# A change to a kernel

A Trainium2 kernel in raw Bass. Each change is traced through the code before it is run; then its result is given, and at the end why.

## The inputs

From the reference program:

~~~python
kernel_name = 'mk_gnn_preln_d1_gnn_r8_d8cb73'
_drawn_inputs = setup_inputs
def setup_inputs(seed: int=0):
    np.random.seed(seed)
    _w = jnp.asarray
    def _rec_inputs():
        import jax
        import jax.numpy as jnp
        _gk = jax.random.key(seed)
        x = -0.0001006 + 1 * jax.random.normal(jax.random.fold_in(_gk, 1), (12500, 48), jnp.float32)
        src = jax.random.randint(jax.random.fold_in(_gk, 2), (400000,), 0, 12500, jnp.int32)
        dst = jnp.minimum((12500 * jax.random.uniform(jax.random.fold_in(_gk, 3), (400000,)) ** 2.0).astype(jnp.int32), 99999)
        _o = jnp.argsort(dst, stable=True)
        src = src[_o]
        dst = dst[_o]
        edge_attr_32 = 0.000189758 + 1.00013 * jax.random.normal(jax.random.fold_in(_gk, 11), (400000, 32), jnp.float32)
        return (x, src, dst, edge_attr_32)
    x, src, dst, edge_attr_32 = _rec_inputs()
    def _L0_gnn_setup():
        import jax, jax.numpy as jnp
        import numpy as np
        N_NODES = 12500
        key = jax.random.key(seed)
        k1, k2, k3, k4, k5, k6 = jax.random.split(key, 6)
        node_dim, edge_dim, hidden = (48, 32, 128)
        E = 200000
        x = jax.random.normal(k1, (N_NODES, node_dim), dtype=jnp.float32)
        edge_index = jax.random.randint(k2, (2, E), 0, N_NODES, dtype=jnp.int64)
        edge_attr = jax.random.normal(k3, (E, edge_dim), dtype=jnp.float32)
        in_dim = 2 * node_dim + edge_dim
        s1 = 1.0 / np.sqrt(in_dim)
        s2 = 1.0 / np.sqrt(hidden)
        W1 = jax.random.uniform(k4, (in_dim, hidden), minval=-s1, maxval=s1, dtype=jnp.float32)
        b1 = jax.random.uniform(k5, (hidden,), minval=-s1, maxval=s1, dtype=jnp.float32)
        W2 = jax.random.uniform(k6, (hidden, node_dim), minval=-s2, maxval=s2, dtype=jnp.float32)
        b2 = jnp.zeros((node_dim,), dtype=jnp.float32)
        return {'x': x, 'edge_index': edge_index, 'edge_attr': edge_attr, 'W1': W1, 'b1': b1, 'W2': W2, 'b2': b2}
    _L0_gnn_all = _L0_gnn_setup()
    _L0_gnn_in = {k: v for k, v in _L0_gnn_all.items() if k in ('W1', 'b1', 'W2', 'b2')}
    del _L0_gnn_all
    return {'x': x, 'src': src, 'dst': dst, 'edge_attr_32': edge_attr_32, 'L0_gnn_W1': _L0_gnn_in['W1'], 'L0_gnn_b1': _L0_gnn_in['b1'], 'L0_gnn_W2': _L0_gnn_in['W2'], 'L0_gnn_b2': _L0_gnn_in['b2']}
def setup_inputs(seed=0):
    import zlib
    import numpy as np
    out = dict(_drawn_inputs(seed))
    spreads = {'L0_gnn_b2': (0.0, 0.1)}
    factors = {}
    for name, (base, spread) in spreads.items():
        noise = np.random.default_rng([zlib.crc32(name.encode()), seed]).standard_normal(out[name].shape)
        drawn = base * np.exp(spread * noise) if base else spread * noise
        out[name] = jnp.asarray(drawn.astype(out[name].dtype))
    for name, factor in factors.items():
        out[name] = (out[name] * factor).astype(out[name].dtype)
    return out
~~~

## The kernel

This version passes the check below. Parts that the changes do not touch are left out, as marked.

~~~python
from contextlib import ExitStack
import concourse.bass as bass
from concourse import mybir
F32 = mybir.dt.float32
I32 = mybir.dt.int32
F32R = mybir.dt.float32r
ALU = mybir.AluOpType
ACT = mybir.ActivationFunctionType
AX = mybir.AxisListType
ds = bass.ds
P = 128
BANK = 512
TILES = 4
SLOTS = 4
WIN = 48
EPS = 1e-5
PAD_NODE = 64
PERIOD = 16
BLOCKS = 9
RUN_PARTS = (6, 5)
RUN_BLOCKS = (5, 4)
PARTS = sum(RUN_PARTS)
LOW_BITS = 12
SPLIT_BITS = 6
WORD_SHIFT = 12
FIELD_SHIFT = 24
FIELD_MARK = 1 << FIELD_SHIFT + SPLIT_BITS - 1
HT_SLOTS = 4
EARLY = 16
EARLY_A = 32
EARLY_B = 8
EARLY_C = 24
FOLD = 4
LEAD = 4
STEP_TILES = (3, 3)
ROUND = len(STEP_TILES)
IDX_SLOTS = 2 * SLOTS
IDX_AHEAD = 3
ROUND_TILES = sum(STEP_TILES)
LEAD_TILES = LEAD // ROUND * ROUND_TILES
GATHER_TILES = PERIOD // ROUND * ROUND_TILES
CYCLE_TILES = GATHER_TILES + TILES
CYCLES = 58
EXTRA = 14
EXTRA_TILES = EXTRA // ROUND * ROUND_TILES
PAD_TILES = 5
COUNT_PIECES = PERIOD
ALL_TILES = EARLY * TILES + LEAD_TILES + CYCLES * CYCLE_TILES - TILES + EXTRA_TILES
def gnn(nc, x_rows, x_main, x_last, x_t, src_t, src_p, dst_t, dst_n, edge_t, w1, b1, w2, b2, out_t):
    feat, n_nodes = x_t.shape
# ... lines 51 to 59 left out
    fetched = LEAD + cycles * PERIOD + EXTRA
    early_tiles = EARLY * TILES
# ... lines 62 to 64 left out
    words = feat + whole
    runs = TILES * len(RUN_PARTS)
    full = n_nodes // P
    last = n_nodes - full * P
    node_tiles = full + 1
# ... lines 70 to 72 left out
    e_row = 64
# ... lines 74 to 78 left out
    pieces = 5
# ... lines 80 to 82 left out
    assert hidden == P and 0 < last < P and feat == WIN and k_rows <= P
    assert chunks * chunk_tiles == node_tiles and chunk_tiles == 2 * units
    assert n_tiles == ALL_TILES and cycles > EARLY + 5
    assert BLOCKS * PARTS >= node_tiles and RUN_PARTS[0] * words <= BANK and 2 * runs == PERIOD
    assert sum(RUN_BLOCKS) == BLOCKS
    assert PERIOD == 4 * SLOTS and LEAD == SLOTS and early_tiles == EARLY_A + EARLY_B + EARLY_C
    assert rounds * gen_cols * gen_k == n_nodes and front_piece * pieces == front
    a_table = nc.dram_tensor("a_table", [padded, hidden], F32).ap()
    b_table = nc.dram_tensor("b_table", [padded, hidden], F32).ap()
    dst_row = nc.dram_tensor("dst_row", [P, n_tiles], F32).ap()
    key_row = nc.dram_tensor("key_row", [P, p_cols], F32).ap()
    base_row = nc.dram_tensor("base_row", [1, groups], F32).ap()
    ctx = ExitStack()
    with ctx:
        def sb(name, shape, dt=F32):
            return ctx.enter_context(nc.sbuf_tensor(name, shape, dt))
        def sem(name):
            return ctx.enter_context(nc.semaphore(name))
        nodes = sb("nodes", [P, padded])
        src_sb = sb("src_sb", [P, n_tiles], I32)
# ... lines 103 to 118 left out
        early_now = sb("early_now", [P, TILES, feat])
        p_h = sb("p_h", [P, TILES, feat])
        rhs_p = sb("rhs_p", [P, hidden])
        p_b2_deg = sb("p_b2_deg", [P, feat])
        p_deg = sb("p_deg", [P, 1])
        key_sb = sb("key_sb", [P, 3, max(p_cols, chunk_tiles * whole // 2)])
        key_iota = sb("key_iota", [P, BLOCKS])
        part_from = sb("part_from", [P, PARTS + 1])
# ... lines 127 to 134 left out
        ident = sb("ident", [P, P])
# ... lines 136 to 150 left out
        w2_sb, b2_bc = w2_wide[:, 0:feat], b2_wide[:, 0:feat]
# ... lines 152 to 196 left out
        p_above = part((PARTS + 1) * TILES).rearrange("p (j t) -> p j t", t=TILES)
        p_mask = part(PARTS * TILES).rearrange("p (j t) -> p j t", t=TILES)
# ... lines 199 to 206 left out
        ps = ctx.enter_context(nc.psum_tensor("ps", [P, 8, BANK], F32))
# ... lines 208 to 214 left out
        ps_out_p = ps[0:feat, 3, FOLD * WIN:(FOLD + 1) * WIN]
# ... lines 216 to 244 left out
        summed, sums_copied, b2_ready = sem("summed"), sem("sums_copied"), sem("b2_ready")
# ... lines 246 to 250 left out
        key_step, key_stored = sem("key_step"), sem("key_stored")
        hi_ready, lo_ready, wide_zero, w_hi_ready, w_lo_ready = sem("hi_ready"), sem("lo_ready"), sem("wide_zero"), sem("w_hi_ready"), sem("w_lo_ready")
        p_key_in, p_loaded, p_dst_in = sem("p_key_in"), sem("p_loaded"), sem("p_dst_in")
        p_hot_ready, p_above_ready, p_mask_ready = sem("p_hot_ready"), sem("p_above_ready"), sem("p_mask_ready")
        p_picked, p_h_ready, p_lhs_ready = sem("p_picked"), sem("p_h_ready"), sem("p_lhs_ready")
        p_dst_hot, p_dst_hot_t, p_r_ready = sem("p_dst_hot"), sem("p_dst_hot_t"), sem("p_r_ready")
        p_b2_ready, p_copied = sem("p_b2_ready"), sem("p_copied")
# ... lines 258 to 286 left out
        def p_tile(c, it):
            return early_tiles + LEAD_TILES + GATHER_TILES + (c + it) * CYCLE_TILES
# ... lines 289 to 311 left out
        def p_group(c, it):
            return EARLY + LEAD + PERIOD + (c + it) * (PERIOD + 1)
        def place_p(c, it):
            return 2 * c + 1 + 2 * it if c < EARLY else c + EARLY + it
        def place_e(c, it):
            return 2 * c + 2 * it
        def step_summed(c, j, it):
            return (c + it) * PERIOD + j + LEAD - 2
# ... lines 320 to 325 left out
        def _(sp):
# ... lines 327 to 406 left out
            def load_tail(g, tile, z_before):
                if z_before is not None:
                    sp.wait_ge(summed, z_before)
                sp.dma_start(p_dst_bc, dst_flat[:, ds(tile * P, e_cols)].partition_broadcast(WIN)).then_inc(p_dst_in, 16)
                sp.dma_start(p_lhs[feat:e_row, :], edge_t[0:edge_feat // 2, ds(tile * P, e_cols)]).then_inc(p_loaded, 16)
                sp.dma_start(p_lhs[e_row + WIN:P, :], edge_t[edge_feat // 2:edge_feat, ds(tile * P, e_cols)]
                             ).then_inc(p_loaded, 16)
                base = sp.value_load(base_i[0:1, ds(g, 1)], min_val=0, max_val=n_nodes - WIN)
                sp.dma_start(rhs_p[e_row:e_row + WIN, :], a_table[ds(base, WIN), :]).then_inc(p_loaded, 16)
            def cycle(c, it, first=False, final=False, more=True):
                for j in range(PERIOD + EXTRA if final else PERIOD):
                    k = LEAD + c * PERIOD + j
                    if k >= SLOTS:
                        load_edges(k, it, False)
                        load_a(k, it)
                    if final and 0 <= j - 8 - EXTRA < pieces:
                        store_front(j - 8 - EXTRA)
                    if j == 0 and 0 < c <= EARLY:
                        load_tail(c - 1 + it, (c - 1 + it) * TILES, step_summed(c - 1, 7, it) if c > 1 else None)
                    if j == (6 if c <= EARLY else 0) and not first:
                        load_tail(p_group(c - 1, it), p_tile(c - 1, it), step_summed(c, 1, it) if c <= EARLY else step_summed(c - 1, 7, it))
                    if j == PERIOD - 2 and more:
                        load_key(c + 1, it)
            for k in range(len(stores)):
# ... lines 431 to 538 left out
        def _(act):
# ... lines 540 to 547 left out
            def keep_words(c):
                part = slice(c * chunk_tiles, (c + 1) * chunk_tiles)
                act.wait_ge(packed, c + 1)
                nc.scalar.copy(h_tab[:, part, 0:feat], x_sb[:, part, :])
                nc.scalar.copy(h_tab[:, part, feat:words], pack_low[c % 2].rearrange("p (j w) -> p j w", w=whole)
                               ).then_inc(words_kept, 1)
# ... lines 554 to 619 left out
            def copy_sums(k, it, n=FOLD):
                act.wait_ge(summed, it * PERIOD + k + 1)
                nc.scalar.copy(sums[:, 0:n * WIN], ps_sum[:, 0:n * WIN]).then_inc(sums_copied, 1)
            def copy_sums_tail(k, it):
                act.wait_ge(summed, it * PERIOD + k + 1)
                nc.scalar.copy(sums_p[:], ps_sum_p).then_inc(p_copied, 1)
            def pick(r, c, it):
                n, t, q = c + it, r // 2, r % 2
                act.wait_ge(summed, step_summed(c, 2 * r + 2, it))
                act.wait_ge(p_mask_ready, n + 1)
                if q == 0 and (t >= 2 or c):
                    act.wait_ge(p_h_ready, n * TILES + t - 1)
                act.sem_inc(waited)
                for j in range(RUN_PARTS[q]):
                    at_j = RUN_PARTS[0] * q + j
                    m = nc.scalar.activation(p_sel[:, t % 2, :, at_j], ps_run[:, q, j * words:(j + 1) * words], ACT.Copy,
                                             scale=p_mask[:, at_j, t:t + 1])
                m.then_inc(p_picked, 1)
            def keep_tail_h(place, turned):
                act.wait_ge(p_dst_hot_t, place + 1)
                act.wait_ge(summed, turned)
                nc.scalar.copy(p_lhs[0:feat, :], ps_p[0:feat, :]).then_inc(p_lhs_ready, 1)
            def keep_early(c, it):
                if c:
                    act.wait_ge(summed, step_summed(c - 1, PERIOD - 1, it))
                else:
                    act.wait_ge(early_ready, 3)
                nc.scalar.copy(early_now[:], early_h[:, ds(it * TILES + c * TILES, TILES), :]).then_inc(early_kept, 1)
            def rectify_tail(z_made):
                act.wait_ge(summed, z_made)
                nc.scalar.activation(p_b2_deg[e_row:e_row + WIN, :], b2_bc[e_row:e_row + WIN, :], ACT.Copy,
                                     scale=p_deg[e_row:e_row + WIN, :]).then_inc(p_b2_ready, 1)
                nc.scalar.activation(p_r, ps_p.rearrange("p (t h) -> p t h", t=TILES), ACT.Relu).then_inc(p_r_ready, 1)
            def cycle(c, it, first=False, final=False):
                for j in range(PERIOD + EXTRA if final else PERIOD):
                    k = LEAD + c * PERIOD + j
                    if k >= 3:
                        weigh_b2(k - 3, it)
                        rectify(k - 3, it)
                    if k + IDX_AHEAD < fetched:
                        take_idx(k + IDX_AHEAD, it)
                    if j == 1 and not first:
                        pick(runs - 1, c - 1, it)
                    if j % 2 and 1 < j < PERIOD and not final:
                        pick((j - 3) // 2, c, it)
                    if (k - 3) % FOLD == FOLD - 1:
                        copy_sums(k - 3, it)
                    if j == 10 and not first:
                        copy_sums_tail(k - 3, it)
                    if j == 4 and 0 < c <= EARLY:
                        copy_sums_tail(k - 3, it)
                    if j == 0 and 0 < c <= EARLY:
                        keep_tail_h(place_e(c - 1, it), step_summed(c - 1, PERIOD - 1, it))
                    if j == 2 and 0 < c <= EARLY:
                        rectify_tail(step_summed(c, 1, it))
                    if j == 6 and not first:
                        keep_tail_h(place_p(c - 1, it), step_summed(c, 5, it))
                    if first and j == 5:
                        act.wait_ge(early_var, 5)
                        nc.scalar.activation(early_stat[:, 3, held:early_tiles], early_stat[:, 2, held:early_tiles], ACT.Sqrt
                                             ).then_inc(early_std, 1)
                    if c == 1 and j == 13:
                        act.wait_ge(early_ready, 4)
                    if j == 13 and c < EARLY:
                        keep_early(c, it)
                    if j == 8 and not first:
                        rectify_tail(step_summed(c, 7, it))
            keep_words(3)
            keep_words(4)
            act.wait_ge(early_var, 4)
# ... lines 690 to 721 left out
        def _(dve):
# ... lines 723 to 845 left out
            def count_inside(q):
                a, b = q * n_tiles // COUNT_PIECES, (q + 1) * n_tiles // COUNT_PIECES
                rel, inner = dst_rel[:, a:b], inside[:, q % 2, 0:b - a]
                nc.vector.tensor_scalar(inner, rel, 0.0, None, ALU.is_ge).then_inc(inside_step, 1)
                dve.wait_ge(inside_step, 2 * q + 1)
                nc.vector.scalar_tensor_tensor(inner, rel, float(WIN), inner, ALU.is_lt, ALU.mult,
                                               accum_out=counted[:, q:q + 1]).then_inc(inside_step, 1)
# ... lines 853 to 900 left out
            def make_hot(k, it):
                s, u, n = it * PERIOD + k, k % IDX_SLOTS, step_tiles(k)
                if k >= IDX_SLOTS:
                    dve.wait_ge(summed, s - IDX_SLOTS + 1)
                nc.vector.tensor_tensor(
                    onehot[:, u, 0:n, :], iota_ps.unsqueeze(1).to_broadcast([P, n, WIN]),
                    dst_rel[:, ds(tile_of(k, it), n)].unsqueeze(2).to_broadcast([P, n, WIN]),
                    ALU.is_equal).then_inc(hot_ready, 1)
            def make_hot_t(k, it):
                s, g, u = it * PERIOD + k, group_of(k, it), k % SLOTS
                dve.wait_ge(dst_loaded[u], 16 * fills(k, it))
                dve.wait_ge(loaded[u], 32 * fills(k, it))
                if k >= SLOTS:
                    dve.wait_ge(summed, z_summed(k - SLOTS, it) if k >= SLOTS + 3 else 1)
                    dve.wait_ge(b2_ready, s - SLOTS + 1)
                cols = step_tiles(k) * P
                nc.vector.tensor_scalar(lhs[0:WIN, u, 0:cols], dst_bc[u], first_node[:, ds(g, 1)], None,
                                        ALU.is_equal, ALU.add, accum_out=deg[:, u:u + 1]).then_inc(hott_ready, 1)
            def add_z(k, it):
                s, u = it * PERIOD + k, k % SLOTS
                if k < 3:
                    dve.wait_ge(z_lead, k + 1)
                else:
                    dve.wait_ge(summed, z_summed(k, it))
                n = step_tiles(k)
                dve.wait_ge(gathered[u], 16 * n * fills(k, it))
                z = gath[:, u, 0:n, :].rearrange("p t h -> p (t h)")
                nc.vector.tensor_tensor(z, ps_z[:, k % 2, 0:n * P], z, ALU.add).then_inc(z_added, 1)
            def add_out(k, it, after_p=None):
                bases = [dve.value_load(base_i[0:1, ds(group_of(k - 1 + h, it), 1)], min_val=0, max_val=n_nodes - WIN)
                         for h in range(2)]
                if k == fetched - 1:
                    dve.wait_ge(end_folded, 1)
                else:
                    dve.wait_ge(summed, fold_summed(k, it))
                if after_p is not None:
                    dve.wait_ge(p_out_added, after_p + 1)
                for h in range(2):
                    if k > 1 or h:
                        dve.wait_ge(out_added, it * PERIOD + k - 1 + h)
                    c0 = (k - 1 + h) % FOLD * WIN
                    at_out = ps_end if k // FOLD == (fetched - 1) // FOLD else ps_out
                    nc.vector.tensor_tensor(out_sb[:, ds(bases[h], WIN)], at_out[0:feat, c0:c0 + WIN],
                                            out_sb[:, ds(bases[h], WIN)], ALU.add).then_inc(out_added, 1)
            def key_hot(t, c, it):
                n = c + it
                if t == 0:
                    dve.wait_ge(p_key_in, 16 * (n + 1))
                if t >= 2 or c:
                    dve.wait_ge(summed, step_summed(c, 4 * t - 4, it))
                else:
                    dve.wait_ge(h_turned, chunks * units)
                nc.vector.tensor_tensor(
                    p_hot[:, t % 2, :, :], p_key[:, t * P:(t + 1) * P].unsqueeze(1).to_broadcast([P, BLOCKS, P]),
                    key_iota_ps.unsqueeze(2).to_broadcast([P, BLOCKS, P]), ALU.is_equal).then_inc(p_hot_ready, 1)
            def part_masks(c, it):
                n = c + it
                if c:
                    dve.wait_ge(p_mask_ready, n)
                nc.vector.tensor_tensor(
                    p_above, src_sb[:, ds(p_tile(c, it), TILES)].unsqueeze(1).to_broadcast([P, PARTS + 1, TILES]),
                    part_from[:].unsqueeze(2).to_broadcast([P, PARTS + 1, TILES]), ALU.is_ge).then_inc(p_above_ready, 1)
                dve.wait_ge(p_above_ready, n + 1)
                if c:
                    dve.wait_ge(p_picked, n * runs)
                nc.vector.tensor_tensor(p_mask, p_above[:, 0:PARTS, :], p_above[:, 1:PARTS + 1, :], ALU.subtract
                                        ).then_inc(p_mask_ready, 1)
            def sum_picked(t, c, it):
                n = c + it
                dve.wait_ge(p_picked, n * runs + 2 * (t + 1))
                if t == 0 and c:
                    dve.wait_ge(p_unpacked, 2 * n)
                nc.vector.tensor_reduce(p_words[:, t, :], p_sel[:, t % 2, :, :], AX.X, ALU.add
                                        ).then_inc(p_h_ready, 1)
            def unpack_words(c, it):
                n = c + it
                done = 3 * n
                shared, m = p_words_i[:, :, feat:words], feat - whole
                dve.wait_ge(p_h_ready, TILES * (n + 1))
                if c:
                    dve.wait_ge(summed, step_summed(c, 5, it))
                    dve.wait_ge(p_unpacked, 2 * n)
                nc.vector.tensor_scalar(p_low, shared, WORD_SHIFT, (1 << LOW_BITS) - 1, ALU.logical_shift_right,
                                        ALU.bitwise_and).then_inc(unpack_step, 1)
# ... lines 985 to 997 left out
            def dst_hot_tail(tile, sums_before):
                if sums_before is not None:
                    dve.wait_ge(summed, sums_before)
                nc.vector.tensor_tensor(
                    p_onehot, iota_ps.unsqueeze(1).to_broadcast([P, TILES, WIN]),
                    dst_rel[:, ds(tile, TILES)].unsqueeze(2).to_broadcast([P, TILES, WIN]),
                    ALU.is_equal).then_inc(p_dst_hot, 1)
            def dst_hot_t_tail(g, place, z_before):
                dve.wait_ge(p_dst_in, 16 * (place + 1))
                dve.wait_ge(p_loaded, 48 * (place + 1))
                if z_before is not None:
                    dve.wait_ge(summed, z_before)
                    dve.wait_ge(p_b2_ready, place)
                nc.vector.tensor_scalar(p_lhs[e_row:e_row + WIN, :], p_dst_bc, first_node[:, ds(g, 1)], None,
                                        ALU.is_equal, ALU.add, accum_out=p_deg[e_row:e_row + WIN, :]
                                        ).then_inc(p_dst_hot_t, 1)
            def add_out_tail(g, folded, it, k):
                base = dve.value_load(base_i[0:1, ds(g, 1)], min_val=0, max_val=n_nodes - WIN)
                dve.wait_ge(summed, folded)
                dve.wait_ge(out_added, it * PERIOD + k + 1)
                nc.vector.tensor_tensor(out_sb[:, ds(base, WIN)], ps_out_p, out_sb[:, ds(base, WIN)], ALU.add
                                        ).then_inc(p_out_added, 1)
            def cycle(c, it, first=False, final=False, more=True):
                for j in range(PERIOD + EXTRA if final else PERIOD):
                    k = LEAD + c * PERIOD + j
                    if k >= 3:
                        add_z(k - 3, it)
                    if j == 4 and not first:
                        sum_picked(3, c - 1, it)
                        unpack_words(c - 1, it)
                    if j == 5 and not first:
                        dst_hot_t_tail(p_group(c - 1, it), place_p(c - 1, it), step_summed(c, 1, it) if c <= EARLY else step_summed(c - 1, 7, it))
                    if j in (3, 7, 11) and not final:
                        key_hot((j + 1) // 4, c, it)
                    if j in (6, 10, 14) and not final:
                        sum_picked((j - 6) // 4, c, it)
                    if j == 0 and 0 < c <= EARLY:
                        dst_hot_tail((c - 1 + it) * TILES, step_summed(c - 1, 9, it) if c > 1 else None)
                    if j == 6 and not first:
                        dst_hot_tail(p_tile(c - 1, it), step_summed(c, 3, it) if c <= EARLY else step_summed(c - 1, 9, it))
                    if j == PERIOD - 1 and more:
                        key_hot(0, c + 1, it)
                    make_hot(k, it)
                    make_hot_t(k, it)
                    ends_e = 0 < c <= EARLY
                    if k % FOLD == 0 and k >= 2 * FOLD:
                        if k == 2 * FOLD:
                            dve.wait_ge(xt_in, 64)
                        add_out(k - 7, it)
                    if k % FOLD == 1 and k >= 2 * FOLD:
                        after = None
                        if not first and j == 13:
                            after = place_p(c - 1, it)
                        if ends_e and j == 9:
                            after = place_e(c - 1, it)
                        add_out(k - 6, it, after)
                    if j == 12 and not first:
                        add_out_tail(p_group(c - 1, it), step_summed(c, 11, it), it, k - 7)
                    if j == 8 and ends_e:
                        add_out_tail(c - 1 + it, step_summed(c, 7, it), it, k - 7)
                    if j == PERIOD - 1 and c < EARLY:
                        dst_hot_t_tail(c + it, place_e(c, it), None if first else step_summed(c, 7, it))
                    if j == 2 and not final:
                        part_masks(c, it)
                    if first and j == 4:
                        early_stats(4)
                    if first and j == 6:
                        write_last_early()
                    if c == EARLY:
                        count_inside(j)
                    if c == cycles - 2 and j == 0:
                        sum_inside()
                    if final and j == 4:
                        set_flags()
# ... lines 1072 to 1089 left out
            make_hot_t(LEAD - 1, 0)
            dve.wait_ge(words_kept, chunks)
            key_hot(0, 0, 0)
            cycle(0, 0, first=True)
            cycle(1, 0)
            with dve.Fori(0, EARLY - 2) as it:
                cycle(2, it)
# ... lines 1097 to 1101 left out
            cycle(cycles - 1, 0, final=True, more=False)
            for k in range(fetched, fetched + 3):
                add_z(k - 3, 0)
            add_out(fetched - 5, 0)
            add_out(fetched - 3, 0)
            add_out(fetched - 1, 0)
            dve.wait_ge(flag_ready, 1)
            outside = dve.value_load(flag[0:1, 0:1], min_val=0, max_val=n_edges)
            with dve.If(outside > 0):
                dve.wait_ge(iota_ready, 6)
                with dve.Fori(0, true_tiles) as t:
                    dve.wait_ge(g_idx_in, 32 * (t + 1))
                    nc.vector.tensor_scalar(gen_dst[:, 0:1], dst_rel[:, ds(t, 1)], 0.0, None, ALU.is_ge).then_inc(g_step, 1)
                    dve.wait_ge(g_step, 6 * t + 1)
                    nc.vector.scalar_tensor_tensor(gen_dst[:, 1:2], dst_rel[:, ds(t, 1)], float(WIN), gen_dst[:, 0:1],
# ... lines 1117 to 1150 left out
        def _(pe):
# ... lines 1152 to 1194 left out
            def make_sums(k, it):
                s, u = it * PERIOD + k, k % SLOTS
                pe.wait_ge(r_ready, s + 1)
                for t in range(step_tiles(k)):
                    mm = nc.tensor.matmul(ps_sum[:, k % FOLD * WIN:(k % FOLD + 1) * WIN], gath[:, u, t, :], onehot[:, k % IDX_SLOTS, t, :],
                                          start=(t == 0), stop=(t == step_tiles(k) - 1))
                mm.then_inc(summed, 1)
            def fold(k, it, n=FOLD):
                to = ps_end if k == fetched - 1 else ps_out
# ... lines 1204 to 1206 left out
                                      start=False, stop=True)
                if k == fetched - 1:
                    mm.then_inc(end_folded, 1)
            def run_p(r, h, c, it):
                n, t, q = c + it, r // 2, r % 2
                if h == 0 and (r >= 2 or c):
                    pe.wait_ge(p_picked, n * runs + r - 1)
                for i in range(RUN_BLOCKS[0] * h, RUN_BLOCKS[0] + RUN_BLOCKS[1] * h):
                    first, m = i + RUN_PARTS[0] * BLOCKS * q, RUN_PARTS[q]
                    nc.tensor.matmul(
                        ps_run[:, q, 0:m * words].rearrange("p (j w) -> p j w", j=m), p_hot[:, t % 2, i, :],
                        h_tab[:, first:first + BLOCKS * (m - 1) + 1:BLOCKS, :],
                        start=(i == 0), stop=(i == BLOCKS - 1))
            def turn_p(c, it):
                pe.wait_ge(p_unpacked, 2 * (c + it + 1))
                pe.sem_inc(waited)
                for t in range(TILES):
                    nc.tensor.transpose(ps_p[0:feat, t * P:(t + 1) * P], p_h[:, t, :], ident[:])
            def turn_e(c, it):
                pe.wait_ge(early_kept, c + it + 1)
                pe.sem_inc(waited)
                for t in range(TILES):
                    nc.tensor.transpose(ps_p[0:feat, t * P:(t + 1) * P], early_now[:, t, :], ident[:])
            def make_z_tail(place):
                pe.wait_ge(p_lhs_ready, place + 1)
                for t in range(TILES):
                    nc.tensor.matmul(ps_p[:, t * P:(t + 1) * P], p_lhs[:, t * P:(t + 1) * P], rhs_p[:],
                                     start=True, stop=True)
            def make_sums_tail(place):
                pe.wait_ge(p_r_ready, place + 1)
                pe.wait_ge(p_dst_hot, place + 1)
                for t in range(TILES):
                    nc.tensor.matmul(ps_sum_p, p_r[:, t, :], p_onehot[:, t, :], start=(t == 0), stop=(t == TILES - 1))
            def fold_tail(place):
                pe.wait_ge(p_copied, place + 1)
                pe.wait_ge(p_b2_ready, place + 1)
                nc.tensor.matmul(ps_out_p, w2_sb, sums_p[:], start=True, stop=False)
                nc.tensor.matmul(ps_out_p, p_b2_deg[e_row:e_row + WIN, :], ident[e_row:e_row + WIN, e_row:e_row + WIN],
                                 start=False, stop=True)
            def count_all():
                pe.wait_ge(inside_step, 2 * COUNT_PIECES + 1)
                pe.wait_ge(p_picked, items * runs)
                nc.tensor.matmul(ps_cov, covered[:], ones_col[:], start=True, stop=True).then_inc(cov_summed, 1)
            def cycle(c, it, first=False, final=False):
                ends_e = 0 < c <= EARLY
                for j in range(PERIOD + EXTRA if final else PERIOD):
                    k = LEAD + c * PERIOD + j
                    make_z(k - 1, it)
                    if k % FOLD == FOLD - 1:
                        fold(k - FOLD, it)
                    if j == 3 and ends_e:
                        make_sums_tail(place_e(c - 1, it))
                    if j == 5 and not first:
                        turn_p(c - 1, it)
                    if j == 1 and ends_e:
                        make_z_tail(place_e(c - 1, it))
                    if j == 7 and not first:
                        make_z_tail(place_p(c - 1, it))
                    if j == 9 and not first:
                        make_sums_tail(place_p(c - 1, it))
                    if j == PERIOD - 1 and c < EARLY:
                        turn_e(c, it)
                    if j == 11 and not first:
                        fold_tail(place_p(c - 1, it))
                    if j == 7 and ends_e:
                        fold_tail(place_e(c - 1, it))
                    make_sums(k - 3, it)
                    if not final:
                        run_p(j // 2, j % 2, c, it)
                    if final and j == 2:
                        count_all()
            pe.wait_ge(wide_ready, 3)
# ... lines 1279 to 1326 left out
_INS = ["x_rows", "x_main", "x_last", "x_t", "src_t", "src_p", "dst_t", "dst_n", "edge_t", "w1", "b1", "w2", "b2"]
# ... lines 1328 to 1342 left out
def kernel(x, src, dst, edge_attr_32, L0_gnn_W1, L0_gnn_b1, L0_gnn_W2, L0_gnn_b2):
# ... lines 1344 to 1349 left out
    for name, a in zip(_INS, given):
        arrays[f"in_{name}"] = a
        args.append(nc.dram_tensor(f"in_{name}", a.shape, mybir.dt.from_np(a.dtype), kind="ExternalInput").ap())
    out = nc.dram_tensor("out_t", given[3].shape, F32, kind="ExternalOutput").ap()
# ... lines 1354 to 1357 left out
~~~

## The check

Each version is built for the chip and then run in the instruction-level simulator with its race detector on. The run must end, and the outputs must be finite and agree with the reference within bounds. A version can fail by a data race, a semaphore race, a deadlock, NaN or inf, wrong values, a read of memory that it has not written, or a refusal by the build. The simulator fills memory that was never written with NaN and refuses most reads of bytes that still belong to an earlier tile.

## Change 1, to the kernel above

~~~diff
--- before.py
+++ after.py
@@ -15,10 +15,9 @@
 WIN = 48
 EPS = 1e-5
 PAD_NODE = 64
-PERIOD = 16
+PERIOD = 8
 BLOCKS = 9
 RUN_PARTS = (6, 5)
-RUN_BLOCKS = (5, 4)
 PARTS = sum(RUN_PARTS)
 LOW_BITS = 12
 SPLIT_BITS = 6
@@ -40,11 +39,11 @@
 LEAD_TILES = LEAD // ROUND * ROUND_TILES
 GATHER_TILES = PERIOD // ROUND * ROUND_TILES
 CYCLE_TILES = GATHER_TILES + TILES
-CYCLES = 58
-EXTRA = 14
+CYCLES = 108
+EXTRA = 12
 EXTRA_TILES = EXTRA // ROUND * ROUND_TILES
-PAD_TILES = 5
-COUNT_PIECES = PERIOD
+PAD_TILES = 7
+COUNT_PIECES = 2 * PERIOD
 ALL_TILES = EARLY * TILES + LEAD_TILES + CYCLES * CYCLE_TILES - TILES + EXTRA_TILES
 def gnn(nc, x_rows, x_main, x_last, x_t, src_t, src_p, dst_t, dst_n, edge_t, w1, b1, w2, b2, out_t):
     feat, n_nodes = x_t.shape
@@ -83,9 +82,8 @@
     assert hidden == P and 0 < last < P and feat == WIN and k_rows <= P
     assert chunks * chunk_tiles == node_tiles and chunk_tiles == 2 * units
     assert n_tiles == ALL_TILES and cycles > EARLY + 5
-    assert BLOCKS * PARTS >= node_tiles and RUN_PARTS[0] * words <= BANK and 2 * runs == PERIOD
-    assert sum(RUN_BLOCKS) == BLOCKS
-    assert PERIOD == 4 * SLOTS and LEAD == SLOTS and early_tiles == EARLY_A + EARLY_B + EARLY_C
+    assert BLOCKS * PARTS >= node_tiles and RUN_PARTS[0] * words <= BANK and runs == PERIOD
+    assert PERIOD == 2 * SLOTS and LEAD == SLOTS and early_tiles == EARLY_A + EARLY_B + EARLY_C
     assert rounds * gen_cols * gen_k == n_nodes and front_piece * pieces == front
     a_table = nc.dram_tensor("a_table", [padded, hidden], F32).ap()
     b_table = nc.dram_tensor("b_table", [padded, hidden], F32).ap()
@@ -119,7 +117,7 @@
         early_now = sb("early_now", [P, TILES, feat])
         p_h = sb("p_h", [P, TILES, feat])
         rhs_p = sb("rhs_p", [P, hidden])
-        p_b2_deg = sb("p_b2_deg", [P, feat])
+        p_b2_deg = sb("p_b2_deg", [P, 2, feat])
         p_deg = sb("p_deg", [P, 1])
         key_sb = sb("key_sb", [P, 3, max(p_cols, chunk_tiles * whole // 2)])
         key_iota = sb("key_iota", [P, BLOCKS])
@@ -251,7 +249,7 @@
         key_step, key_stored = sem("key_step"), sem("key_stored")
         hi_ready, lo_ready, wide_zero, w_hi_ready, w_lo_ready = sem("hi_ready"), sem("lo_ready"), sem("wide_zero"), sem("w_hi_ready"), sem("w_lo_ready")
         p_key_in, p_loaded, p_dst_in = sem("p_key_in"), sem("p_loaded"), sem("p_dst_in")
-        p_hot_ready, p_above_ready, p_mask_ready = sem("p_hot_ready"), sem("p_above_ready"), sem("p_mask_ready")
+        p_hot_ready, p_run_done, p_above_ready, p_mask_ready = sem("p_hot_ready"), sem("p_run_done"), sem("p_above_ready"), sem("p_mask_ready")
         p_picked, p_h_ready, p_lhs_ready = sem("p_picked"), sem("p_h_ready"), sem("p_lhs_ready")
         p_dst_hot, p_dst_hot_t, p_r_ready = sem("p_dst_hot"), sem("p_dst_hot_t"), sem("p_r_ready")
         p_b2_ready, p_copied = sem("p_b2_ready"), sem("p_copied")
@@ -419,12 +417,13 @@
                     if k >= SLOTS:
                         load_edges(k, it, False)
                         load_a(k, it)
-                    if final and 0 <= j - 8 - EXTRA < pieces:
-                        store_front(j - 8 - EXTRA)
+                    if final and 0 <= j - 2 - EXTRA < pieces:
+                        store_front(j - 2 - EXTRA)
                     if j == 0 and 0 < c <= EARLY:
-                        load_tail(c - 1 + it, (c - 1 + it) * TILES, step_summed(c - 1, 7, it) if c > 1 else None)
-                    if j == (6 if c <= EARLY else 0) and not first:
-                        load_tail(p_group(c - 1, it), p_tile(c - 1, it), step_summed(c, 1, it) if c <= EARLY else step_summed(c - 1, 7, it))
+                        load_tail(c - 1 + it, (c - 1 + it) * TILES, step_summed(c - 1, 6, it) if c > 1 else None)
+                    if j == 4 and not first:
+                        load_tail(p_group(c - 1, it), p_tile(c - 1, it),
+                                  step_summed(c, 2, it) if c <= EARLY else step_summed(c - 1, 6, it))
                     if j == PERIOD - 2 and more:
                         load_key(c + 1, it)
             for k in range(len(stores)):
@@ -625,8 +624,8 @@
                 nc.scalar.copy(sums_p[:], ps_sum_p).then_inc(p_copied, 1)
             def pick(r, c, it):
                 n, t, q = c + it, r // 2, r % 2
-                act.wait_ge(summed, step_summed(c, 2 * r + 2, it))
-                act.wait_ge(p_mask_ready, n + 1)
+                act.wait_ge(p_run_done, n * runs + r + 1)
+                act.wait_ge(p_mask_ready, 2 * n + t // 2 + 1)
                 if q == 0 and (t >= 2 or c):
                     act.wait_ge(p_h_ready, n * TILES + t - 1)
                 act.sem_inc(waited)
@@ -641,13 +640,13 @@
                 nc.scalar.copy(p_lhs[0:feat, :], ps_p[0:feat, :]).then_inc(p_lhs_ready, 1)
             def keep_early(c, it):
                 if c:
-                    act.wait_ge(summed, step_summed(c - 1, PERIOD - 1, it))
+                    act.wait_ge(summed, step_summed(c, 0, it))
                 else:
                     act.wait_ge(early_ready, 3)
                 nc.scalar.copy(early_now[:], early_h[:, ds(it * TILES + c * TILES, TILES), :]).then_inc(early_kept, 1)
-            def rectify_tail(z_made):
+            def rectify_tail(z_made, b):
                 act.wait_ge(summed, z_made)
-                nc.scalar.activation(p_b2_deg[e_row:e_row + WIN, :], b2_bc[e_row:e_row + WIN, :], ACT.Copy,
+                nc.scalar.activation(p_b2_deg[e_row:e_row + WIN, b, :], b2_bc[e_row:e_row + WIN, :], ACT.Copy,
                                      scale=p_deg[e_row:e_row + WIN, :]).then_inc(p_b2_ready, 1)
                 nc.scalar.activation(p_r, ps_p.rearrange("p (t h) -> p t h", t=TILES), ACT.Relu).then_inc(p_r_ready, 1)
             def cycle(c, it, first=False, final=False):
@@ -658,32 +657,30 @@
                         rectify(k - 3, it)
                     if k + IDX_AHEAD < fetched:
                         take_idx(k + IDX_AHEAD, it)
-                    if j == 1 and not first:
+                    if j == 0 and not first:
                         pick(runs - 1, c - 1, it)
-                    if j % 2 and 1 < j < PERIOD and not final:
-                        pick((j - 3) // 2, c, it)
+                    if 0 < j < PERIOD and not final:
+                        pick(j - 1, c, it)
                     if (k - 3) % FOLD == FOLD - 1:
                         copy_sums(k - 3, it)
-                    if j == 10 and not first:
+                    if j == 2 and c >= 2 or j == 6 and 0 < c <= EARLY or j == PERIOD + 2:
                         copy_sums_tail(k - 3, it)
-                    if j == 4 and 0 < c <= EARLY:
-                        copy_sums_tail(k - 3, it)
-                    if j == 0 and 0 < c <= EARLY:
-                        keep_tail_h(place_e(c - 1, it), step_summed(c - 1, PERIOD - 1, it))
-                    if j == 2 and 0 < c <= EARLY:
-                        rectify_tail(step_summed(c, 1, it))
-                    if j == 6 and not first:
-                        keep_tail_h(place_p(c - 1, it), step_summed(c, 5, it))
+                    if j == 1 and 0 < c <= EARLY:
+                        keep_tail_h(place_e(c - 1, it), step_summed(c, 0, it))
+                    if j == 3 and 0 < c <= EARLY:
+                        rectify_tail(step_summed(c, 2, it), 0)
+                    if j == 5 and not first:
+                        keep_tail_h(place_p(c - 1, it), step_summed(c, 4, it))
+                    if j == 7 and not first:
+                        rectify_tail(step_summed(c, 6, it), 1)
                     if first and j == 5:
                         act.wait_ge(early_var, 5)
                         nc.scalar.activation(early_stat[:, 3, held:early_tiles], early_stat[:, 2, held:early_tiles], ACT.Sqrt
                                              ).then_inc(early_std, 1)
-                    if c == 1 and j == 13:
+                    if c == 1 and j == 6:
                         act.wait_ge(early_ready, 4)
-                    if j == 13 and c < EARLY:
+                    if j == 6 and c < EARLY:
                         keep_early(c, it)
-                    if j == 8 and not first:
-                        rectify_tail(step_summed(c, 7, it))
             keep_words(3)
             keep_words(4)
             act.wait_ge(early_var, 4)
@@ -947,24 +944,24 @@
                 if t == 0:
                     dve.wait_ge(p_key_in, 16 * (n + 1))
                 if t >= 2 or c:
-                    dve.wait_ge(summed, step_summed(c, 4 * t - 4, it))
+                    dve.wait_ge(p_run_done, n * runs + 2 * (t - 1))
                 else:
                     dve.wait_ge(h_turned, chunks * units)
                 nc.vector.tensor_tensor(
                     p_hot[:, t % 2, :, :], p_key[:, t * P:(t + 1) * P].unsqueeze(1).to_broadcast([P, BLOCKS, P]),
                     key_iota_ps.unsqueeze(2).to_broadcast([P, BLOCKS, P]), ALU.is_equal).then_inc(p_hot_ready, 1)
-            def part_masks(c, it):
-                n = c + it
+            def part_masks(h, c, it):
+                n, tiles = c + it, slice(2 * h, 2 * h + 2)
                 if c:
-                    dve.wait_ge(p_mask_ready, n)
+                    dve.wait_ge(p_mask_ready, 2 * n + h - 1)
                 nc.vector.tensor_tensor(
-                    p_above, src_sb[:, ds(p_tile(c, it), TILES)].unsqueeze(1).to_broadcast([P, PARTS + 1, TILES]),
-                    part_from[:].unsqueeze(2).to_broadcast([P, PARTS + 1, TILES]), ALU.is_ge).then_inc(p_above_ready, 1)
-                dve.wait_ge(p_above_ready, n + 1)
+                    p_above[:, :, tiles], src_sb[:, ds(p_tile(c, it) + 2 * h, 2)].unsqueeze(1).to_broadcast([P, PARTS + 1, 2]),
+                    part_from[:].unsqueeze(2).to_broadcast([P, PARTS + 1, 2]), ALU.is_ge).then_inc(p_above_ready, 1)
+                dve.wait_ge(p_above_ready, 2 * n + h + 1)
                 if c:
-                    dve.wait_ge(p_picked, n * runs)
-                nc.vector.tensor_tensor(p_mask, p_above[:, 0:PARTS, :], p_above[:, 1:PARTS + 1, :], ALU.subtract
-                                        ).then_inc(p_mask_ready, 1)
+                    dve.wait_ge(p_picked, n * runs - (0 if h else runs // 2))
+                nc.vector.tensor_tensor(p_mask[:, :, tiles], p_above[:, 0:PARTS, tiles], p_above[:, 1:PARTS + 1, tiles],
+                                        ALU.subtract).then_inc(p_mask_ready, 1)
             def sum_picked(t, c, it):
                 n = c + it
                 dve.wait_ge(p_picked, n * runs + 2 * (t + 1))
@@ -978,7 +975,7 @@
                 shared, m = p_words_i[:, :, feat:words], feat - whole
                 dve.wait_ge(p_h_ready, TILES * (n + 1))
                 if c:
-                    dve.wait_ge(summed, step_summed(c, 5, it))
+                    dve.wait_ge(summed, step_summed(c, 4, it))
                     dve.wait_ge(p_unpacked, 2 * n)
                 nc.vector.tensor_scalar(p_low, shared, WORD_SHIFT, (1 << LOW_BITS) - 1, ALU.logical_shift_right,
                                         ALU.bitwise_and).then_inc(unpack_step, 1)
@@ -1022,49 +1019,57 @@
                     k = LEAD + c * PERIOD + j
                     if k >= 3:
                         add_z(k - 3, it)
-                    if j == 4 and not first:
+                    if j == 0 and not first:
+                        sum_picked(2, c - 1, it)
+                    if j == 2 and not first:
                         sum_picked(3, c - 1, it)
                         unpack_words(c - 1, it)
+                    if j in (4, 6) and not final:
+                        sum_picked((j - 4) // 2, c, it)
+                    make_hot(k, it)
+                    make_hot_t(k, it)
+                    if j == 1 and 0 < c <= EARLY:
+                        dst_hot_t_tail(c - 1 + it, place_e(c - 1, it), step_summed(c - 1, 6, it) if c > 1 else None)
+                    if j == 2 and 0 < c <= EARLY:
+                        dst_hot_tail((c - 1 + it) * TILES, step_summed(c, 0, it) if c > 1 else None)
                     if j == 5 and not first:
-                        dst_hot_t_tail(p_group(c - 1, it), place_p(c - 1, it), step_summed(c, 1, it) if c <= EARLY else step_summed(c - 1, 7, it))
-                    if j in (3, 7, 11) and not final:
-                        key_hot((j + 1) // 4, c, it)
-                    if j in (6, 10, 14) and not final:
-                        sum_picked((j - 6) // 4, c, it)
-                    if j == 0 and 0 < c <= EARLY:
-                        dst_hot_tail((c - 1 + it) * TILES, step_summed(c - 1, 9, it) if c > 1 else None)
+                        dst_hot_t_tail(p_group(c - 1, it), place_p(c - 1, it),
+                                       step_summed(c, 2, it) if c <= EARLY else step_summed(c - 1, 6, it))
                     if j == 6 and not first:
-                        dst_hot_tail(p_tile(c - 1, it), step_summed(c, 3, it) if c <= EARLY else step_summed(c - 1, 9, it))
+                        dst_hot_tail(p_tile(c - 1, it), step_summed(c, 4, it) if c <= EARLY else step_summed(c, 0, it))
+                    if j in (1, 3, 5) and not final:
+                        key_hot((j + 1) // 2, c, it)
                     if j == PERIOD - 1 and more:
                         key_hot(0, c + 1, it)
-                    make_hot(k, it)
-                    make_hot_t(k, it)
-                    ends_e = 0 < c <= EARLY
+                        part_masks(0, c + 1, it)
+                    if j == 2 and not final:
+                        part_masks(1, c, it)
+                    ends_e = 1 < c <= EARLY + 1
                     if k % FOLD == 0 and k >= 2 * FOLD:
                         if k == 2 * FOLD:
                             dve.wait_ge(xt_in, 64)
                         add_out(k - 7, it)
                     if k % FOLD == 1 and k >= 2 * FOLD:
                         after = None
-                        if not first and j == 13:
+                        if j == 1 and ends_e:
+                            after = place_e(c - 2, it)
+                        if j == 5 and c >= 2:
+                            after = place_p(c - 2, it)
+                        if j == PERIOD + 5:
                             after = place_p(c - 1, it)
-                        if ends_e and j == 9:
-                            after = place_e(c - 1, it)
                         add_out(k - 6, it, after)
-                    if j == 12 and not first:
+                    if j == 0 and ends_e:
+                        add_out_tail(c - 2 + it, step_summed(c - 1, 7, it), it, k - 7)
+                    if j == 4 and c >= 2:
+                        add_out_tail(p_group(c - 2, it), step_summed(c, 3, it), it, k - 7)
+                    if j == PERIOD + 4:
                         add_out_tail(p_group(c - 1, it), step_summed(c, 11, it), it, k - 7)
-                    if j == 8 and ends_e:
-                        add_out_tail(c - 1 + it, step_summed(c, 7, it), it, k - 7)
-                    if j == PERIOD - 1 and c < EARLY:
-                        dst_hot_t_tail(c + it, place_e(c, it), None if first else step_summed(c, 7, it))
-                    if j == 2 and not final:
-                        part_masks(c, it)
                     if first and j == 4:
                         early_stats(4)
                     if first and j == 6:
                         write_last_early()
-                    if c == EARLY:
-                        count_inside(j)
+                    if EARLY <= c < EARLY + 2:
+                        count_inside(j + PERIOD * (c - EARLY))
                     if c == cycles - 2 and j == 0:
                         sum_inside()
                     if final and j == 4:
@@ -1090,6 +1095,7 @@
             make_hot_t(LEAD - 1, 0)
             dve.wait_ge(words_kept, chunks)
             key_hot(0, 0, 0)
+            part_masks(0, 0, 0)
             cycle(0, 0, first=True)
             cycle(1, 0)
             with dve.Fori(0, EARLY - 2) as it:
@@ -1207,16 +1213,19 @@
                                       start=False, stop=True)
                 if k == fetched - 1:
                     mm.then_inc(end_folded, 1)
-            def run_p(r, h, c, it):
+            def run_p(r, c, it):
                 n, t, q = c + it, r // 2, r % 2
-                if h == 0 and (r >= 2 or c):
+                if q == 0:
+                    pe.wait_ge(p_hot_ready, n * TILES + t + 1)
+                if r >= 2 or c:
                     pe.wait_ge(p_picked, n * runs + r - 1)
-                for i in range(RUN_BLOCKS[0] * h, RUN_BLOCKS[0] + RUN_BLOCKS[1] * h):
+                for i in range(BLOCKS):
                     first, m = i + RUN_PARTS[0] * BLOCKS * q, RUN_PARTS[q]
-                    nc.tensor.matmul(
+                    mm = nc.tensor.matmul(
                         ps_run[:, q, 0:m * words].rearrange("p (j w) -> p j w", j=m), p_hot[:, t % 2, i, :],
                         h_tab[:, first:first + BLOCKS * (m - 1) + 1:BLOCKS, :],
                         start=(i == 0), stop=(i == BLOCKS - 1))
+                mm.then_inc(p_run_done, 1)
             def turn_p(c, it):
                 pe.wait_ge(p_unpacked, 2 * (c + it + 1))
                 pe.sem_inc(waited)
@@ -1237,11 +1246,11 @@
                 pe.wait_ge(p_dst_hot, place + 1)
                 for t in range(TILES):
                     nc.tensor.matmul(ps_sum_p, p_r[:, t, :], p_onehot[:, t, :], start=(t == 0), stop=(t == TILES - 1))
-            def fold_tail(place):
+            def fold_tail(place, b):
                 pe.wait_ge(p_copied, place + 1)
                 pe.wait_ge(p_b2_ready, place + 1)
                 nc.tensor.matmul(ps_out_p, w2_sb, sums_p[:], start=True, stop=False)
-                nc.tensor.matmul(ps_out_p, p_b2_deg[e_row:e_row + WIN, :], ident[e_row:e_row + WIN, e_row:e_row + WIN],
+                nc.tensor.matmul(ps_out_p, p_b2_deg[e_row:e_row + WIN, b, :], ident[e_row:e_row + WIN, e_row:e_row + WIN],
                                  start=False, stop=True)
             def count_all():
                 pe.wait_ge(inside_step, 2 * COUNT_PIECES + 1)
@@ -1254,25 +1263,29 @@
                     make_z(k - 1, it)
                     if k % FOLD == FOLD - 1:
                         fold(k - FOLD, it)
-                    if j == 3 and ends_e:
+                    if j == 0 and c >= 2:
+                        make_sums_tail(place_p(c - 2, it))
+                    if j == PERIOD:
+                        make_sums_tail(place_p(c - 1, it))
+                    if j == 0 and ends_e:
+                        turn_e(c - 1, it)
+                    if j == 2 and ends_e:
+                        make_z_tail(place_e(c - 1, it))
+                    if j == 4 and ends_e:
                         make_sums_tail(place_e(c - 1, it))
-                    if j == 5 and not first:
+                    if j == 4 and not first:
                         turn_p(c - 1, it)
-                    if j == 1 and ends_e:
-                        make_z_tail(place_e(c - 1, it))
-                    if j == 7 and not first:
+                    if j == 6 and not first:
                         make_z_tail(place_p(c - 1, it))
-                    if j == 9 and not first:
-                        make_sums_tail(place_p(c - 1, it))
-                    if j == PERIOD - 1 and c < EARLY:
-                        turn_e(c, it)
-                    if j == 11 and not first:
-                        fold_tail(place_p(c - 1, it))
+                    if j == 3 and c >= 2:
+                        fold_tail(place_p(c - 2, it), 1)
+                    if j == PERIOD + 3:
+                        fold_tail(place_p(c - 1, it), 1)
                     if j == 7 and ends_e:
-                        fold_tail(place_e(c - 1, it))
+                        fold_tail(place_e(c - 1, it), 0)
                     make_sums(k - 3, it)
                     if not final:
-                        run_p(j // 2, j % 2, c, it)
+                        run_p(j, c, it)
                     if final and j == 2:
                         count_all()
             pe.wait_ge(wide_ready, 3)
~~~

### Trace

1. Hunks in order:
- Constants: `PERIOD` 16→8, `CYCLES` 58→108, `EXTRA` 14→12, `PAD_TILES` 5→7, `COUNT_PIECES` stays 16, `RUN_BLOCKS` is gone.
- Asserts: `runs == PERIOD`, `PERIOD == 2 * SLOTS`.
- `p_b2_deg` becomes `[P, 2, feat]`; semaphore `p_run_done` is new.
- SP: `store_front` at j 14..18; `load_tail` waits and slot j==4.
- ACT: `pick` waits on `p_run_done` and the half-mask count; `keep_early`, `rectify_tail(…, b)` and the tail copies move.
- DVE: `key_hot` wait, `part_masks` in halves of `p_above`/`p_mask`, `unpack_words` wait, reordered cycle, `count_inside` over two cycles, `add_out_tail` one cycle later.
- DVE prologue: `part_masks(0, 0, 0)`.
- PE: `run_p` does nine blocks and increments `p_run_done`; `fold_tail(place, b)`; tail slots move.

2. Sizes. `GATHER_TILES` = 8/2*6 = 24, `CYCLE_TILES` = 28. `ALL_TILES` = 64+12+108*28-4+36 = 3132; the old value was 64+12+58*52-4+42 = 3130. 400000/128 = 3125 true tiles, and 7 pad tiles make 3132. `runs` = 4*2 = 8 = `PERIOD`. `p_b2_deg` grows by 192 bytes per partition. The asserts shown fit.

3. Meaning of `step_summed(c, j, it)`. In slot j, k-3 = 8c+j+1, so `make_sums` brings `summed` to 8c+j+2, which equals `(c + it) * PERIOD + j + LEAD - 2`. A wait on it covers every PE instruction of slot j placed before `make_sums`.

4. Can the two tails clash in `ps_p`? In cycle c, PE runs `turn_e` j0, `make_z_tail` e j2, `turn_p` j4, `make_z_tail` p j6. `turn_e` overwrites the z that ACT reads at j7 of the previous cycle, and `early_kept` was raised at j6, too early to help. `make_sums_tail(place_p(c - 2, it))` precedes it on PE with `pe.wait_ge(p_r_ready, place + 1)`, and PE waits in order. At j4, `make_sums_tail` of e likewise precedes `turn_p`. Both are ordered.

5. `p_b2_deg`: p writes half 1 at j7, `fold_tail(…, 1)` reads it at j3 of the next cycle, and the next write waits `step_summed(c, 6)`. Half 0 is written at j3 and read at j7; the next write waits slot 2 of the following cycle. `p_r`: writes at j3 and j7 wait slots 2 and 6, after readers at j0 and j4. `sums_p`: copies at j2 and j6, readers at j3 and j7. `p_onehot`: while `c <= EARLY`, writes at j2 and j6 wait slots 0 and 4 (the very first needs no wait); in later cycles the write at j6 waits slot 0. These are closed by those waits.

6. Place counts. Cycle 1 copies e0 (place 0) at j6; cycle 2 copies p0 (1) at j2 and e1 (2) at j6; cycle 17 copies p15 (31); cycle 18 copies p16 (32). Increment order matches `place + 1`. DVE adds e(c-2) at j0 and p(c-2) at j4, with `after` at j1 and j5. The loop lines 1097 to 1101 are left out; `place_p(c - 2, it)` needs cycle `EARLY + 1` outside a loop, and that cannot be settled here.

7. Picking pipeline. `run_p(r)` waits `p_picked` n*8+r-1, so its half of `ps_run` is free. `pick(r)` waits `p_run_done` n*8+r+1. `key_hot(3)` at j5 waits run 4 of the cycle, done in slot 3; PE needs it at j6. `pick(0)` waits `p_h_ready` 4n-1, supplied by `sum_picked(2, c - 1, it)` at DVE j0. No cycle.
Mask halves: `part_masks(0, c+1)` waits `p_picked` 8(c+1)-4, so tiles 0 and 1 are consumed; `part_masks(1, c)` waits 8c. `pick` waits 2n+1 or 2n+2. Ordered.

8. Does the final drain still match the new `EXTRA`? Take `fetched = LEAD + cycles * PERIOD + EXTRA`. With old values that is 4+928+14 = 946, last k 945, which is 1 mod 4. New: 4+864+12 = 880, last k 879, which is 3 mod 4.

9. `add_out(kk)` handles indices kk-1 and kk, and waits `dve.wait_ge(out_added, it * PERIOD + k - 1 + h)`. So kk-1 increments must exist before h=0. In the cycle, k=8 calls `add_out(1)`, taking the count to 2; k=9 calls `add_out(3)`, which waits 2 and takes it to 4; k=12 calls `add_out(5)`, waiting 4. The chain holds: after `add_out(kk)` the count is kk+1.

10. Old end: k=944 calls `add_out(937)`; k=945 calls `add_out(939)`, count 940. Then `add_out(fetched - 5, 0)` = 941 waits 940, then 943, then 945. All are met, as a passing version requires.

11. New end: the final cycle has c=107 and j 0..19, so k 860..879. At j=16, k=876 calls `add_out(869)`, count 870. At j=17, k=877 calls `add_out(871)`, waits 870, count 872. k=878 and 879 are 2 and 3 mod 4 and call nothing. The code after the loop is untouched: `add_out(fetched - 5, 0)` is `add_out(875)`. Its h=0 waits `out_added` >= 874 while the count is 872.

12. Could other increments reach 874? `out_added` is incremented in `add_out` only, among printed lines; `add_out_tail` increments `p_out_added`. The `add_z` calls between the loop and the drain raise `z_added`. Hunk offsets are +5 at old line 1090 and +6 at old line 1207, the difference being the one added `part_masks` line, so no further `add_out` was inserted. Indices 872 and 873 have no call: 8 indices remain and three calls cover 6. The later calls sit behind the blocked DVE queue, so nothing can supply the missing two.

13. The PE and ACT ends (lines 690 to 721, 1279 onward, and part of `fold`) are left out but also unchanged. The old last fold group held two steps; the new one holds four, so they may mismatch too. Not needed for the finding.

14. Weighing: the steady-state reordering is ordered by the waits traced. The drain fault is independent of schedule: DVE is expected to stop at `out_added` >= 874 with the count held at 872. An earlier race remains only a possibility in unseen lines. The forecast is a hang near the end of the run.

Verdict before the run: it deadlocks (chance of passing: 4 in 100).

### Result

The version deadlocked.

~~~text
DeadlockException: Deadlock detected!
simulate(): machine quiescent with 5 timeline(s) still parked — deadlock:
  Core 0: DVE waits for an instruction of its own.
  The program has branches, so an instruction said to be still to come may never run.
  Core 0: DVE is stuck at I-10710 (FusedRegOps, just before kernel.py:940): out_added (Sem171) is 872 and must be >= 874. DVE I-7964 (TensorTensor, kernel.py:940) would add 1, but comes 1 instruction after this wait, on the same engine; 5 more instructions would add to it.
  Core 0: PL is stuck at I-10185 (EventSemaphore): barrier_Pool_Activation_PE_DVE_SP_gather (Sem96) is 2 and must be >= 4. DVE I-10180 (Drain) would add 1, but comes 64 instructions after I-10710, where DVE is stuck; 1 more instruction would add to it.
  Core 0: PE is stuck at I-10179 (EventSemaphore): barrier_Pool_Activation_PE_DVE_SP_release (Sem97) is 0 and must be >= 1. PL I-10186 (EventSemaphore) would add 4, but comes 1 instruction after I-10185, where PL is stuck.
  Core 0: ACT is stuck at I-10177 (EventSemaphore): barrier_Pool_Activation_PE_DVE_SP_release (Sem97) is 0 and must be >= 1. PL I-10186 (EventSemaphore) would add 4, but comes 1 instruction after I-10185, where PL is stuck.
  Core 0: SP is stuck at I-2144 (EventSemaphore, just before kernel.py:468): out_added (Sem171) is 872 and must be >= 880. DVE I-7964 (TensorTensor, kernel.py:940) would add 1, but comes 1 instruction after I-10710, where DVE is stuck; 5 more instructions would add to it.
~~~

## Trying a fix

Step 11 found this fault: `EXTRA = 12` makes `fetched` 880, so DVE's `add_out(fetched - 5, 0)` needs `out_added` at 874 while it is 872. A repair must restore the old remainder, 2 modulo `FOLD`. One more drain call would still leave `add_out(877)` on the ordinary `fold_summed` wait for the final group.

~~~diff
--- before.py
+++ after.py
@@ -41,7 +41,7 @@
 CYCLE_TILES = GATHER_TILES + TILES
 CYCLES = 108
-EXTRA = 12
+EXTRA = 14
 EXTRA_TILES = EXTRA // ROUND * ROUND_TILES
-PAD_TILES = 7
+PAD_TILES = 13
 COUNT_PIECES = 2 * PERIOD
 ALL_TILES = EARLY * TILES + LEAD_TILES + CYCLES * CYCLE_TILES - TILES + EXTRA_TILES
~~~

`fetched` becomes 882. Slots 880 and 881 call `add_out(873)` and `add_out(875)`, raising `out_added` to 876; the drain calls 877, 879 and 881 bring it to 882. The last fold group has two steps again, as the unchanged ends likely expect. `ALL_TILES` is 3138, which is 3125 plus 13. New risks are a few more table columns in SBUF, the unseen handling of padding, and a race hidden behind the hang. Chance of passing: 77 in 100.

The patched version passed the check.

The patched version passed, so with 882 steps the unchanged drain meets its waits and no second fault shows; it was not run on a chip. The patch cures the fault. It gives up the change's shorter `EXTRA` for the old 14 and adds six pad tiles. The forecast guessed at the left-out ends and padding; the pass bears that out only for this size. The word "must" before the patch was too strong: restoring the remainder is one repair. Another place to mend is the drain's fixed list of three calls together with `if k == fetched - 1:` in `add_out`; it rests on the left-out ends of PE and ACT.

## Why change 1 failed

The rule comes from the code's own waits: each addition in `add_out` waits for all earlier ones, so every index needs exactly one call, in order. Before the change the remainder of `fetched` modulo `FOLD` protected these lines: the loop's last call ended just where the drain's first call begins. No assert ties `EXTRA` to that remainder. A chip would likely hang too (not run): the Trainium skill's page on debugging hangs lists unsatisfiable semaphore waits as a cause.

The trace in hindsight. The forecast was right, and by the true cause. Steps 8 to 12 decided it.

Step 13 left the PE and ACT ends open. In the failing run both reached the release barrier, so neither end hung; whether their values were right with `EXTRA = 12` rests on left-out lines. The patched version returns to the old remainder, so its pass does not settle that. The trace did not notice that `add_out(877)`, whose sums are in `ps_end`, has the ordinary `fold_summed` wait and not the one on `end_folded`: it needs `summed` at 881, and 880 steps bring it only to 880. Step 6 rightly leaves the left-out loop lines open; the patched version passes with them as they are.

To carry over. When a change to a pipeline's length alters its remainder modulo a group size, recount the unchanged drain calls: the last count reached inside the loop must meet the first wait after it, and every index must be covered once.
